# Bidirectional LSTM, fused convolution, and two-direction offset-sampled convolution with normalisation

A Trainium2 kernel in raw Bass, and a series of changes to it. Each change is traced through the code, then its result is given.

The kernel runs a bidirectional LSTM over 64 steps, adds a linear projection to the input, normalises, and evaluates a fused convolution and an offset branch. The sampling phase then runs 64 slots, 32 for each direction `a`, with tiles alternating over `par`. In each slot the GPSIMD engine stages `xc` and `oc`, and TensorE's `project` writes weighted features into PSUM banks 3 to 6 and, for the ninth tap, bank 0, while `dist` writes distances into banks 0 to 2. The scalar engine takes absolute values into `vt` and `v8`, the vector engine clamps them and copies features into `yt`, `product` accumulates in bank 7, and `gather` adds that into the running sums. Counting semaphores such as `d_ready`, `d_read`, `y_ready`, `v_ready` and `out_ready` order every hand-over.

## The inputs

The reference program's inputs, by name, type and shape:

~~~text
x: float32 [8, 32, 64, 64]
L0_conv_W_ih_f: float32 [64, 32]
L0_conv_W_hh_f: float32 [64, 16]
L0_conv_b_ih_f: float32 [64]
L0_conv_b_hh_f: float32 [64]
L0_conv_W_ih_b: float32 [64, 32]
L0_conv_W_hh_b: float32 [64, 16]
L0_conv_b_ih_b: float32 [64]
L0_conv_b_hh_b: float32 [64]
L0_conv_W_lin: float32 [32, 32]
L0_conv_b_lin: float32 [32]
L1_conv_conv_w: float32 [32, 32, 3, 3]
L1_conv_conv_b: float32 [32]
L1_conv_offx_dw_w: float32 [32, 1, 3, 3]
L1_conv_offx_dw_b: float32 [32]
L1_conv_offx_bn_g: float32 [32]
L1_conv_offx_bn_b: float32 [32]
L1_conv_offx_pw_w: float32 [9, 32, 1, 1]
L1_conv_offx_pw_b: float32 [9]
L1_conv_offy_dw_w: float32 [32, 1, 3, 3]
L1_conv_offy_dw_b: float32 [32]
L1_conv_offy_bn_g: float32 [32]
L1_conv_offy_bn_b: float32 [32]
L1_conv_offy_pw_w: float32 [9, 32, 1, 1]
L1_conv_offy_pw_b: float32 [9]
L1_conv_dscx_w: float32 [32, 32, 9]
L1_conv_dscy_w: float32 [32, 32, 9]
L1_conv_fus_w: float32 [32, 96, 1, 1]
L1_conv_fus_bn_g: float32 [32]
L1_conv_fus_bn_b: float32 [32]
~~~

## The kernel

This version passes the check below. Parts that the changes do not touch are left out, as marked.

~~~python
import concourse.bass as bass
from concourse import mybir
from contextlib import ExitStack
F32 = mybir.dt.float32
BF16 = mybir.dt.bfloat16
P = 128
Q = 4
C = 32
S = 64
PIX = S * S
L = 2 * PIX
HID = 16
K = 9
SEQ = 2 * S
DQ = Q * HID
GROUP = 4
NG = S // GROUP
ROWS = 8
CH = ROWS * S
NCH = L // CH
PAD = S + 2
PARTS = 3
ONE_ROW = 3 * C + PARTS * K
NROW = ONE_ROW + 2
HROWS = ROWS // 2
SL = HROWS * S
NSEL = Q * 4 + 2
GN_EPS = 1e-5
BN_EPS = 1e-5
GN1, GN2, BN, BNF = range(4)
(V_BLIN, V_CONVB, V_FG, V_FB, V_G1, V_G2) = range(6)
V_DWB, V_BNG, V_BNB, V_PWB = 6, 8, 10, 12
NVEC = 14
def build(nc, x, wx, whh, wlin, gate_bias, gate_ind, cw, fus, dsc, dwd, pw, dm, vec, avg, sel, pos, out):
    ACT = mybir.ActivationFunctionType
    ALU = mybir.AluOpType
    AX = mybir.AxisListType
    ds = bass.ds
    ctx = ExitStack()
    with ctx:
        def sb(name, shape, dt=F32):
            return ctx.enter_context(nc.sbuf_tensor(name, shape, dt))
        def sem(name):
            return ctx.enter_context(nc.semaphore(name))
# ... lines 45 to 61 left out
        psum = ctx.enter_context(nc.psum_tensor("psum", [P, 8 * CH], F32))
# ... lines 63 to 70 left out
        def region(n):
            nonlocal o
            o += n
            return wide[:, o - n:o]
# ... lines 75 to 98 left out
        o = 0
        wcv = wc[:, :, :].rearrange("p a (k o) -> p a k o", k=K)
        xc = region(2 * SL).rearrange("p (a n) -> p a n", a=2)
        vt = region(2 * 4 * Q * SL).rearrange("p (a k q n) -> p a k q n", a=2, k=4, q=Q)
        v8 = region(2 * 2 * SL).rearrange("p (a q n) -> p a q n", a=2, q=2)
        yt = region(2 * Q * HROWS * P).rearrange("p (a q r m) -> p a q r m", a=2, q=Q, r=HROWS)
        oc = region(SL).bitcast(BF16).rearrange("p (a n) -> p a n", a=2)
        assert o <= 2 * L
        fin = h_y
        of = offs[:, :].bitcast(F32)
        stats_y = of[:, 0:2 * NCH * 6].rearrange("p (n s) -> p n s", s=6)
        cw_s = of[:, 0:K * P].rearrange("p (k m) -> p k m", k=K)
        cwf = of[:, K * P:2 * K * P].rearrange("p (k m) -> p k m", k=K)
        fus_s = of[:, 2 * K * P:2 * K * P + P]
        dmask = seq[0:ONE_ROW + 1, L:L + ONE_ROW + 1].bitcast(BF16).rearrange("p (a n) -> p a n", a=2)
        dwd_s = of[:, L // 2:L // 2 + 2 * K * C].rearrange("p (a k m) -> p a k m", a=2, k=K)
        stats_hy = of[:, L // 2 + 2 * K * C:L // 2 + 2 * K * C + NCH * 6].rearrange("p (n s) -> p n s", s=6)
        ob = [offs[:, a * L:(a + 1) * L] for a in range(2)]
        x_in = [sem(f"x_in{n}") for n in range(4)]; lstm_in = sem("lstm_in"); conv_in = sem("conv_in"); misc_in = sem("misc_in")
        pos_in = sem("pos_in"); dmask_in = sem("dmask_in"); act_turn = sem("act_turn"); stored = sem("stored"); stored_pool = sem("stored_pool")
        mean_in = sem("mean_in"); mean_out = sem("mean_out"); dev_in = sem("dev_in")
        var_out = sem("var_out"); sqrt_in = sem("sqrt_in"); sqrt_out = sem("sqrt_out")
        norm_done = sem("norm_done"); link = sem("link")
        xg_ready = sem("xg_ready"); gb_ready = sem("gb_ready"); gb_zero = sem("gb_zero"); halved = sem("halved")
        gates_ready = [sem(f"gates_ready{b}") for b in range(2)]
        sig_ready = [sem(f"sig_ready{b}") for b in range(2)]
        prod_ready = [sem(f"prod_ready{b}") for b in range(2)]
        c_ready = [sem(f"c_ready{b}") for b in range(2)]
        tc_ready = [sem(f"tc_ready{b}") for b in range(2)]
        h_ready = [sem(f"h_ready{b}") for b in range(2)]
        xst_ready = sem("xst_ready"); x_used = sem("x_used")
        hf_stored = sem("hf_stored"); h_stored = sem("h_stored"); h_last = sem("h_last")
        pool_turn = sem("pool_turn"); pe_turn = sem("pe_turn")
        lin_ready = sem("lin_ready"); x1_ready = sem("x1_ready")
        fuse_mm = sem("fuse_mm"); zeroed = sem("zeroed"); fuse_ev = sem("fuse_ev"); pool_chain = sem("pool_chain")
        pad_zero = sem("pad_zero"); pad_ready = [sem(f"pad_ready{b}") for b in range(2)]
        conv_mm = sem("conv_mm"); conv_ev = sem("conv_ev"); hx_mm = sem("hx_mm"); hx_ev = sem("hx_ev")
        hy_mm = sem("hy_mm"); hy_ev = sem("hy_ev")
        relu_x = sem("relu_x"); relu_y = sem("relu_y")
        off_mm, part1, rest1, part2, rest2, part3 = ([sem(f"{n}{a}") for a in "xy"]
                                                     for n in ("off_mm", "part1", "rest1", "part2", "rest2", "part3"))
        y8_zero = sem("y8_zero"); y8_half = sem("y8_half")
        xc_ready = sem("xc_ready"); oc_ready = sem("oc_ready"); d_ready = sem("d_ready"); d_read = sem("d_read"); v_ready = sem("v_ready")
        y_ready = sem("y_ready"); y_read = sem("y_read"); y8_ready = sem("y8_ready")
        out_ready = sem("out_ready"); out_read = sem("out_read"); fin_relu = sem("fin_relu"); fin_ready = sem("fin_ready")
        def pad_rows(b, row, dy, dx, n):
            return pad[:, b, ds(row + dy, n), dx:dx + S]
        def stream_gates(b, j):
            c0 = (4 * (j // GROUP) + 2 * b) * CH
            return psum[:, c0:c0 + 2 * CH].rearrange("p (g f t) -> p g f t", g=4, f=GROUP)[:, :, j % GROUP]
        UNROLL = 2 * GROUP
        ACT_UNROLL = 2 * UNROLL
        HATS = 9
        def hat_tile(par, i):
            return v8[:, par, :, :] if i == 8 else vt[:, par, i // 2, 2 * (i % 2):2 * (i % 2) + 2, :]
        USES, Y8_USE = 10, 0
        USE_BANK = (0, 1, 2, 0, 1, 2, 0, 1, 2, 1)
        USE_FREE = (-3, 0, -1, 1, 2, 3, 4, 5, 6, 8)
        def hat_use(i):
            return i if i < Y8_USE else i + 1
        Y_BANK, O_BANK = (3, 4, 5, 6), 7
        PAIRS = 5
        NORM_BANK = 7
        KINDS = 3
        ROUNDS = 4
        RC = NCH // ROUNDS
        block = ctx.enter_context(nc.Block())
        def load_x(queue, n, qs):
            b, rows = n // 2, slice((n % 2) * S // 2, (n % 2 + 1) * S // 2)
            for q in qs:
                queue.dma_start(xv[C * q:C * q + C, b, rows], x[2 * q + b, :, rows, :]).then_inc(x_in[n], 16)
        def store_out(queue, c, qs, landed):
            b, h0 = c // 4, 16 * (c % 4)
            for q in qs:
                queue.dma_start(out[2 * q + b, :, h0:h0 + 16, :],
                                fin.rearrange("p (b h w) -> p b h w", b=2, h=S)[C * q:C * q + C, b, h0:h0 + 16]
                                ).then_inc(landed, 16)
# ... lines 176 to 193 left out
        def _(pool):
            chain = [0]
            def step(ins):
                chain[0] += 1
                ins.then_inc(pool_chain, 1)
                pool.wait_ge(pool_chain, chain[0])
            nc.gpsimd.memset(gi_f32, 0.0)
            nc.gpsimd.memset(gb_f32, 0.0).then_inc(gb_zero, 1)
            nc.gpsimd.memset(y8[:, :, :, :, :], 0.0).then_inc(y8_zero, 1)
            nc.gpsimd.memset(cells, 0.0)
            nc.gpsimd.memset(hst, 0.0).then_inc(zeroed, 1)
            nc.gpsimd.nop().then_inc(h_stored, 2)
            def stage_x(rows, rows_b, par):
                nc.gpsimd.tensor_copy(xst[:, par, 0].rearrange("p f (b t) -> p f b t", b=2),
                                      xg[:, :, rows, :].rearrange("p b f t -> p f b t"))
                nc.gpsimd.tensor_copy(xst[:, par, 1, ::-1].rearrange("p f (b t) -> p f b t", b=2),
                                      xg[:, :, rows_b, :].rearrange("p b f t -> p f b t")).then_inc(xst_ready, 1)
            def store_h(rows, rows_b, par, count, stores, staged):
                for b in range(2):
                    pool.wait_ge(h_ready[b], count)
                pool.wait_ge(xst_ready, staged)
                pool.sem_inc(pool_turn, 1)
                tile = hst[:, par * GROUP:(par + 1) * GROUP]
                nc.gpsimd.tensor_copy(hall[0:DQ, rows].rearrange("p f b t -> p f (b t)"), tile[0:DQ]).then_inc(hf_stored, 1)
                pool.wait_ge(hf_stored, stores)
                pool.sem_inc(pool_turn, 1)
                nc.gpsimd.tensor_copy(hall[DQ:P, rows_b].rearrange("p f b t -> p f (b t)"), tile[DQ:P, ::-1]
                                      ).then_inc(h_stored, 1)
            def halve(w, by):
                return nc.gpsimd.tensor_scalar(w, w, by, 1.0, ALU.mult, ALU.mult)
            pool.wait_ge(lstm_in, 16 * 5)
            pool.sem_inc(pool_turn, 1)
            halve(wx_s[:, :, 1:4, :], 0.5)
            halve(whh_s[:, 0, :], 0.5)
            halve(whh_s[:, 1:4, :], 0.25)
            halve(wlin_s, 0.5).then_inc(halved, 1)
            pool.wait_ge(xst_ready, 1)
            stage_x(ds(GROUP, GROUP), ds(S - 2 * GROUP, GROUP), 1)
            with pool.Fori(0, NG // 2 - 1) as it:
                for par in range(2):
                    pool.wait_ge(x_used, it * 2 + (par + 1))
                    pool.wait_ge(h_stored, it * 2 + (par + 2))
                    pool.sem_inc(pool_turn, 1)
                    stage_x(ds(it * (2 * GROUP) + (par + 2) * GROUP, GROUP),
                            ds(it * (-2 * GROUP) + (S - (par + 3) * GROUP), GROUP), par)
# ... lines 239 to 241 left out
            store_h(ds(S - 2 * GROUP, GROUP), ds(GROUP, GROUP), 0, S - GROUP + 1, NG - 1, NG)
            pool.wait_ge(h_stored, 2 + NG - 1)
            pool.wait_ge(x_used, NG)
            nc.gpsimd.memset(pad[:, :, 0:PAD:PAD - 1, :], 0.0).then_inc(pad_zero, 1)
            nc.gpsimd.memset(pad[:, :, 1:1 + S, 0:PAD:PAD - 1], 0.0).then_inc(pad_zero, 1)
            for a in range(2):
                pool.wait_ge(off_mm[a], 2 * ROUNDS)
            def chunk(a, b, r, g, fresh):
                for par in range(2):
                    if not fresh:
                        pool.wait_ge(d_ready, r * (2 * HATS) + (2 * HATS * g + HATS * par - HATS))
                    r4 = ds(r * ROWS + (1 + HROWS * par), HROWS)
                    src = pad[:, b, r4, 1:1 + S] if a == 0 else pad[:, b, 1:1 + S, r4].rearrange("p h w -> p w h")
                    nc.gpsimd.tensor_copy(oc[0:NROW, par, :], offs[0:NROW, ds(r * CH + (a * L + b * PIX + par * SL), SL)]
                                          ).then_inc(oc_ready, 1)
                    nc.gpsimd.tensor_copy(xc[:, par, :].rearrange("p (r n) -> p r n", r=HROWS), src).then_inc(xc_ready, 1)
            pool.wait_ge(pos_in, 32)
            for a in range(2):
                pool.wait_ge(part3[a], 2 * ROUNDS)
            for a in range(2):
                for b in range(2):
                    g0 = a * NCH + b * 8
                    if g0 == 0:
                        chunk(a, b, 0, 0, True)
                    if g0 == NCH:
                        pool.wait_ge(y_ready, Q * 2 * NCH)
                        step(nc.gpsimd.tensor_copy(wc[:, 0, :], wc[:, 1, :]))
                    with pool.Fori(1 if g0 == 0 else 0, 8) as r:
                        chunk(a, b, r, g0, False)
            for c in range(8):
                pool.wait_ge(fin_ready, c + 1)
                store_out(pool, c, (2, 3), stored_pool)
            pool.wait_ge(stored_pool, 16 * 8 * 2)
        @block.scalar
        def _(act):
            for n in range(4):
                load_x(act, n, (2, 3))
            act.dma_start(vecs[:, :], vec).then_inc(misc_in, 16)
            act.dma_start(avgs[:, :, :], avg).then_inc(misc_in, 16)
            act.dma_start(gb_f, gate_bias).then_inc(lstm_in, 16)
            act.wait_ge(gb_zero, 1)
            act.dma_start(gi_b[0:12, :], gate_ind.bitcast(BF16)).then_inc(lstm_in, 16)
            def norm_sqrt(i, n):
                act.wait_ge(sqrt_in, i + 1)
                nc.scalar.activation(nt[:, 3, 0:n], nt[:, 2, 0:n], ACT.Sqrt).then_inc(sqrt_out, 1)
# ... lines 287 to 297 left out
            def gate_functions(b, j, count):
                act.wait_ge(gates_ready[b], count)
                nc.scalar.activation(cells[:, b, 0:4, :], stream_gates(b, j), ACT.Tanh).then_inc(sig_ready[b], 1)
            def cell_tanh(b, count):
                act.wait_ge(c_ready[b], count)
                nc.scalar.activation(tc_[:, b], cells[:, b, 4, :], ACT.Tanh, scale=0.5).then_inc(tc_ready[b], 1)
            def act_step(j, count):
                for b in range(2):
                    gate_functions(b, j, count)
                    cell_tanh(b, count)
# ... lines 308 to 310 left out
            for a in range(2):
                act.wait_ge(fuse_mm, a + 1)
                nc.scalar.activation(wc[:, a, :], ps[a][:, 0:K * C], ACT.Copy, scale=-1.0).then_inc(fuse_ev, 1)
            act.wait_ge(fuse_mm, 3)
            for n in range(3):
                m = min(4, K - 4 * n) * P
                last = nc.scalar.activation(of[:, K * P + 4 * P * n:K * P + 4 * P * n + m], ps[(2, 3, 6)[n]][:, 0:m], ACT.Copy)
            nc.scalar.activation(cbias, ps[6][:, P:P + 1], ACT.Copy).then_inc(fuse_ev, 1)
            norm_sqrt(GN2, 2)
            act.wait_ge(norm_done, GN2 + 1)
# ... lines 321 to 323 left out
            with act.Fori(0, NCH // 2) as it:
                for par in range(2):
                    act.wait_ge(conv_mm, it * 2 + (par + 1))
                    nc.scalar.activation(acc[:, ds(it * (2 * CH) + par * CH, CH)], ps[par][:, :], ACT.Identity,
                                         bias=cbias[:, 0:1]).then_inc(conv_ev, 1)
                    act.wait_ge(hy_mm, it * 2 + (par + 1))
                    nc.scalar.activation(h_y[:, ds(it * (2 * CH) + par * CH, CH)], ps[4 + par][:, :], ACT.Identity,
                                         bias=vecs[:, V_DWB + 1:V_DWB + 2]).then_inc(hy_ev, 1)
            norm_sqrt(BN, 2)
            def relu_image(b):
                v = h_y[:, b * PIX:(b + 1) * PIX]
                nc.scalar.activation(v, v, ACT.Relu, bias=coef[:, BN, 1, 1:2], scale=coef[:, BN, 0, 1:2]
                                     ).then_inc(relu_y, 1)
            def parts_x(rd):
                for ready, done in ((off_mm[0], part1[0]), (rest1[0], part2[0]), (rest2[0], part3[0])):
                    for n in range(2):
                        act.wait_ge(ready, 2 * rd + n + 1)
                        nc.scalar.activation(ob[0][0:ONE_ROW + 1, (RC * rd + 2 * n) * CH:(RC * rd + 2 * n + 2) * CH],
                                             psum[0:ONE_ROW + 1, 2 * n * CH:(2 * n + 2) * CH], ACT.Identity,
                                             bias=vecs[0:ONE_ROW + 1, V_PWB:V_PWB + 1]).then_inc(done, 1)
            act.wait_ge(norm_done, BN + 1)
# ... lines 345 to 347 left out
            for rd in range(1, ROUNDS):
                parts_x(rd)
            act.wait_ge(y8_zero, 1)
            with act.Fori(0, 2 * NCH) as g:
                for par in range(2):
                    act.wait_ge(y8_ready, g * 2 + (par + 1))
                    for e in range(2):
                        half = slice(S * e, S * e + S)
                        last = nc.scalar.activation(y8[half, par, :, e:Q:2, :],
                                                    ps[USE_BANK[Y8_USE]][half, 0:2 * HROWS * C].rearrange(
                                                        "p (r q m) -> p r q m", r=HROWS, q=2), ACT.Copy)
                    last.then_inc(d_read, 1)
                    for i in range(HATS):
                        act.wait_ge(d_ready, g * (2 * HATS) + (par * HATS + i + 1))
                        nc.scalar.activation(hat_tile(par, i), ps[USE_BANK[hat_use(i)]].rearrange("p (q n) -> p q n", q=2),
                                             ACT.Abs).then_inc(d_read, 1)
            norm_sqrt(BNF, 1)
            act.wait_ge(norm_done, BNF + 1)
            for c in range(8):
                v = ds(c * (L // 8), L // 8)
                nc.scalar.activation(fin[:, v], acc[:, v], ACT.Relu, bias=coef[:, BNF, 1, 0:1],
                                     scale=coef[:, BNF, 0, 0:1]).then_inc(fin_relu, 1)
        @block.vector
        def _(dve):
            chain = [0]
            def step(ins):
                chain[0] += 1
                ins.then_inc(link, 1)
                dve.wait_ge(link, chain[0])
            def norm(i, n, eps, gamma, beta):
                v = nc.vector
                m, var = mv[:, 0:n, 0], mv[:, 0:n, 1]
                t = [nt[:, j, 0:n] for j in range(8)]
                sc, sh = coef[:, i, 0, 0:n], coef[:, i, 1, 0:n]
                gm, gv = ps[NORM_BANK][:, 0:n], ps[NORM_BANK][:, 8:8 + n]
                v.tensor_copy(t[0], m).then_inc(mean_in, 1)
                dve.wait_ge(mean_out, i + 1)
# ... lines 385 to 388 left out
                dve.wait_ge(var_out, i + 1)
                v.tensor_scalar(t[2], gv, float(eps), None, ALU.add).then_inc(sqrt_in, 1)
                dve.wait_ge(sqrt_out, i + 1)
                step(v.reciprocal(t[4], t[3]))
# ... lines 393 to 395 left out
                step(v.tensor_tensor(sc, t[4], t[5], ALU.mult))
                if gamma is not None:
                    step(v.tensor_tensor(sc, sc, gamma, ALU.mult))
                step(v.tensor_tensor(t[7], t[6], sc, ALU.mult))
                if beta is None:
                    ins = v.tensor_scalar(sh, t[7], -1.0, None, ALU.mult)
                else:
                    ins = v.tensor_tensor(sh, beta, t[7], ALU.subtract)
                ins.then_inc(norm_done, 1)
                dve.wait_ge(norm_done, i + 1)
            def stats_of(src, b, lo=0, hi=NCH // 2):
                for r in range(lo, hi):
                    n = b * (NCH // 2) + r
                    last = nc.vector.bn_stats(stats[:, n, :], src(b, r))
                return last
            def aggregate(n):
                for j in range(n):
                    k = NCH // n
                    last = nc.vector.bn_aggr(mv[:, j, :], stats[:, j * k:(j + 1) * k, :])
                step(last)
# ... lines 416 to 441 left out
            def cell(b, count):
                dve.wait_ge(sig_ready[b], count)
                nc.vector.scalar_tensor_tensor(prod[:, b].rearrange("p (g n) -> p g n", g=2), cells[:, b, 1:3, :], 1.0,
                                               cells[:, b, 0:5:4, :], ALU.add, ALU.mult).then_inc(prod_ready[b], 1)
                dve.wait_ge(prod_ready[b], count)
                nc.vector.scalar_tensor_tensor(cells[:, b, 4, :], prod[:, b, S:2 * S], 0.5, prod[:, b, 0:S],
                                               ALU.mult, ALU.add).then_inc(c_ready[b], 1)
            def hidden(b, j, count, group=None):
                if group is not None:
                    dve.wait_ge(h_stored, group)
                dve.wait_ge(tc_ready[b], count)
                nc.vector.scalar_tensor_tensor(hst[:, j, b * S:(b + 1) * S], cells[:, b, 3, :], 1.0, tc_[:, b],
                                               ALU.add, ALU.mult).then_inc(h_ready[b], 1)
            def dve_step(j, count, group):
                for b in range(2):
                    cell(b, count)
                    hidden(b, j, count, group if b == 0 and j % GROUP == 0 else None)
# ... lines 459 to 467 left out
            def stats_x1(c):
                dve.wait_ge(x1_ready, 4 + 4 * (c + 1))
                for b in range(2):
                    last = nc.vector.bn_stats(stats[:, b * (NCH // 2) + c, :], flat(xs)(b, c))
                return last
            nc.vector.nop().then_inc(x1_ready, 4)
            for n in range(NCH):
                dve.wait_ge(lin_ready, n + 1)
                for b in range(2):
                    xr = xv[:, b, 4 * n:4 * n + 4, :]
                    nc.vector.scalar_tensor_tensor(
                        xr, ps[4 + n % 2][:, :].rearrange("p (f b t) -> p b f t", f=4, b=2)[:, b],
                        vecs[:, V_BLIN:V_BLIN + 1], xr, ALU.add, ALU.add).then_inc(x1_ready, 1)
                if n % 2 == 0 and n > 0:
                    stats_x1(n // 2 - 1)
            dve.wait_ge(x1_ready, 4 + 2 * NCH)
            step(stats_x1(NCH // 2 - 1))
            aggregate(2)
            norm(GN2, 2, GN_EPS, None, None)
            dve.wait_ge(pad_zero, 2)
            nc.vector.tensor_scalar(pad[:, 0, 1:1 + S, 1:1 + S], xv[:, 0], coef[:, GN2, 0, 0:1],
                                    coef[:, GN2, 1, 0:1], ALU.mult, ALU.add).then_inc(pad_ready[0], 1)
            for n in range(NCH):
                v = h_x[:, n * CH:(n + 1) * CH]
                dve.wait_ge(hx_mm, n + 1)
                nc.vector.tensor_scalar(v, ps[2 + n % 2][:, :], vecs[:, V_DWB:V_DWB + 1], None, ALU.add).then_inc(hx_ev, 1)
                dve.wait_ge(hy_ev, n + 1)
                nc.vector.bn_stats(stats_hy[:, n, :], h_y[:, n * CH:(n + 1) * CH])
                dve.wait_ge(hx_ev, n + 1)
                last = nc.vector.bn_stats(stats[:, n, :], v)
# ... lines 498 to 501 left out
            def relu_round(rd):
                v = h_x[:, rd * RC * CH:(rd + 1) * RC * CH]
                step(nc.vector.tensor_scalar(v, v, coef[:, BN, 0, 0:1], coef[:, BN, 1, 0:1], ALU.mult, ALU.add))
                nc.vector.tensor_scalar(v, v, 0.0, None, ALU.max).then_inc(relu_x, 1)
            def parts_y(rd):
                for ready, done in ((off_mm[1], part1[1]), (rest1[1], part2[1]), (rest2[1], part3[1])):
                    for n in range(2):
                        dve.wait_ge(ready, 2 * rd + n + 1)
                        nc.vector.tensor_scalar(ob[1][0:ONE_ROW + 1, (RC * rd + 2 * n) * CH:(RC * rd + 2 * n + 2) * CH],
                                                psum[0:ONE_ROW + 1, (RC + 2 * n) * CH:(RC + 2 * n + 2) * CH],
                                                vecs[0:ONE_ROW + 1, V_PWB + 1:V_PWB + 2], None, ALU.add).then_inc(done, 1)
            relu_round(0)
            for rd in range(ROUNDS):
                if rd + 1 < ROUNDS:
                    relu_round(rd + 1)
                parts_y(rd)
            nc.vector.nop().then_inc(out_read, 2)
            def hats(r, g, par, between=None):
                for k in range(PAIRS):
                    if k < 2:
                        evac_y(r, g, par, 2 * k)
                    v = v8[:, par] if k == 4 else vt[:, par, k]
                    dve.wait_ge(d_read, r * (2 * USES) + (g * 2 * USES + par * USES + min(2 * k + 2, HATS) + 1))
                    nc.vector.tensor_scalar(v, v, 1.0, 1.0, ALU.min, ALU.subtract).then_inc(v_ready, 1)
                    if k == 2 and between is not None:
                        gather(*between)
            def evac_y(r, g, par, q):
                dve.wait_ge(y_ready, r * (2 * Q) + (g * 2 * Q + par * Q + q + 2))
                nc.vector.tensor_copy(yt[:, par, q:q + 2], psum[:, Y_BANK[q] * CH:(Y_BANK[q] + 2) * CH].rearrange(
                    "p (q r m) -> p q r m", q=2, r=HROWS)).then_inc(y_read, 1)
            def sums_of(a, b, r, par):
                r4 = ds(r * ROWS + HROWS * par, HROWS)
                return accv[:, b, r4, :] if a == 0 else accv[:, b, :, r4].rearrange("p h w -> p w h")
            def gather(a, b, r, par, count, before=None):
                dve.wait_ge(out_ready, count)
                if before is not None:
                    dve.wait_ge(out_read, count + 1)
                v = sums_of(a, b, r, par)
                nc.vector.tensor_tensor(v, ps[O_BANK][:, 0:SL].rearrange("p (r n) -> p r n", r=HROWS), v,
                                        ALU.add).then_inc(out_read, 1)
                if before is not None:
                    slot_stats(*before)
            def slot_stats(b, r, par):
                return nc.vector.bn_stats(stats_y[:, ds(r * 2 + (b * NCH + par), 1), :].rearrange("p o s -> p (o s)"),
                                          sums_of(1, b, r, par))
            dve.wait_ge(part3[0], 2 * ROUNDS)
            for a in range(2):
                for b in range(2):
                    g0 = a * NCH + b * 8
                    def chunk(r, rprev, ahead):
                        if ahead:
                            before = (a, b, rprev, 1, r * 2 + 2 * g0, (b, rprev, 0) if a == 1 else None)
                        elif g0:
                            last = (g0 // 8 - 1) % 2
                            before = ((g0 // 8 - 1) // 2, last, 7, 1, 2 * g0, (last, 7, 0) if g0 > NCH else None)
                        else:
                            before = None
                        hats(r, g0, 0, before)
                        hats(r, g0, 1, (a, b, r, 0, r * 2 + (2 * g0 + 1),
                                        None if a == 0 else (b, rprev, 1) if ahead else (0, 7, 1) if b == 1 else None))
                    chunk(0, None, False)
                    with dve.Fori(1, 8) as r:
                        chunk(r, r - 1, True)
            gather(1, 1, 7, 1, 2 * 2 * NCH, (1, 7, 0))
            dve.wait_ge(out_read, 2 + 2 * 2 * NCH)
# ... lines 567 to 574 left out
        def _(pe):
            mm = nc.tensor.matmul
            def norm_mm(i, n):
                m = avgs[:, 0 if i <= GN2 else 1, :]
                pe.wait_ge(mean_in, i + 1)
                mm(ps[NORM_BANK][:, 0:n], m, nt[:, 0, 0:n], start=True, stop=True).then_inc(mean_out, 1)
                pe.wait_ge(dev_in, i + 1)
                mm(ps[NORM_BANK][:, 8:8 + n], m, nt[:, 1, 0:n], start=True, stop=True).then_inc(var_out, 1)
            pe.wait_ge(misc_in, 32)
            norm_mm(GN1, 2)
# ... lines 585 to 597 left out
            def gates_h(b, j, count):
                pe.wait_ge(h_ready[b], count)
                pe.sem_inc(pe_turn, 1)
                gates = stream_gates(b, j)
                for g in range(4):
                    for d in range(2):
                        half = slice(DQ * d, DQ * d + DQ)
                        last = mm(gates[half, g], whh_s[:, g, half],
                                  hst[:, (j - 1) % UNROLL, b * S:(b + 1) * S], start=False, stop=True,
                                  skip_group_check=True)
                last.then_inc(gates_ready[b], 1)
# ... lines 609 to 614 left out
            def pe_step(j, count, group):
                for b in range(2):
                    gates_h(b, j, count)
                    if group is not None:
                        gates_x(b, j % GROUP, 1 - j // GROUP, group)
# ... lines 620 to 626 left out
            def fuse(t):
                for a in range(2):
                    last = mm(ps[a][:, t * C:(t + 1) * C], dsc_s[:, a, t, :], f23_s[:, a, :], start=(t == 0), stop=(t == K - 1))
                    if t == K - 1:
                        last.then_inc(fuse_mm, 1)
                mm(ps[(2, 3, 6)[t // 4]][:, (t % 4) * P:(t % 4 + 1) * P], cw_s[:, t, :], fus_s, start=(t % 4 == 0),
                   stop=(t % 4 == 3))
# ... lines 634 to 636 left out
            for n in range(NCH):
                pe.wait_ge(x1_ready, 2 * n + 2)
                mm(ps[4 + n % 2], wlin_s, seq[:, n * 4 * SEQ:(n + 1) * 4 * SEQ], start=True, stop=True).then_inc(lin_ready, 1)
                if 1 <= n <= K:
                    fuse(n - 1)
            mm(ps[6][:, P:P + 1], fus_s, vecs[:, V_CONVB:V_CONVB + 1], start=False, stop=True).then_inc(fuse_mm, 1)
            norm_mm(GN2, 2)
            pe.wait_ge(fuse_ev, 3)
# ... lines 645 to 665 left out
            for rd in range(ROUNDS):
# ... lines 667 to 669 left out
                for n in range(RC):
                    if rd > 0 and n % 2 == 0:
                        for a in range(2):
                            pe.wait_ge(part3[a], 2 * rd - 2 + n // 2 + 1)
                    r0 = slice((n0 + n) * ROWS, (n0 + n + 1) * ROWS)
                    for a in range(2):
                        for q in range(Q):
                            at = (q + a + 1) % Q
                            rows = slice(C * at, C * at + C)
                            rhs = hv[0][rows, b, r0, :] if a == 0 else hv[1][rows, b, :, r0].rearrange("p h w -> p w h")
                            last = mm(ps[RC * a + n][C * q:C * q + C, :], pws[rows, a, :], rhs, start=True, stop=True)
                        if n % 2 == 1:
                            last.then_inc(off_mm[a], 1)
                for m, (ready, done) in enumerate(((part1, rest1), (part2, rest2))):
                    for n in range(RC):
                        for a in range(2):
                            if n % 2 == 0:
                                pe.wait_ge(ready[a], 2 * rd + n // 2 + 1)
                            last = mm(ps[RC * a + n][0:ONE_ROW + 1, :], dmask[:, m, :],
                                      ob[a][0:ONE_ROW + 1, (RC * rd + n) * CH:(RC * rd + n + 1) * CH],
                                      start=False, stop=True, skip_group_check=True)
                            if n % 2 == 1:
                                last.then_inc(done[a], 1)
            COLUMN_TILES = [slice(C * j, C * j + C) for j in range(4)]
            def free_bank(s, slots, u):
                if not (isinstance(s, int) and (s + slots) * USES + USE_FREE[u] <= 0):
                    pe.wait_ge(d_read, s * USES + (slots * USES + USE_FREE[u]))
            def dist(s, slots, par, i):
                free_bank(s, slots, hat_use(i))
                bank = ps[USE_BANK[hat_use(i)]]
                for e in range(2):
                    k = 4 * Q + e if i == 8 else 4 * (2 * (i % 2) + e) + i // 2
                    for c in COLUMN_TILES:
                        last = mm(bank[c, e * SL:(e + 1) * SL], sels[:, k, c], oc[0:NROW, par, :],
                                  start=(e == 0), stop=(e == 1))
                last.then_inc(d_ready, 1)
            def project(s, slots, par):
                if not (isinstance(s, int) and s + slots < 1):
                    pe.wait_ge(y_read, s * 2 + slots * 2)
                free_bank(s, slots, Y8_USE)
                for r in range(HROWS):
                    pair = (0, 1) if r < 2 else (2, 3)
                    if r == 2:
                        pe.wait_ge(y8_half, s + (slots + 1))
                    for r8 in (r * 2 % HROWS, r * 2 % HROWS + 1):
                        for q in pair:
                            c, e = slice(C * q, C * q + C), q % 2
                            at = (2 * r8 + q // 2) * C
                            last = mm(ps[USE_BANK[Y8_USE]][S * e:S * e + S, at:at + C], xc[c, par, r8 * S:(r8 + 1) * S],
                                      wcv[c, 0, 8, :], start=(r8 == 0 and q < 2), stop=True, skip_group_check=True)
                        if r8 == HROWS - 1:
                            last.then_inc(y8_half if r < 2 else y8_ready, 1)
                    for e in range(2):
                        for q in range(Q):
                            c = slice(C * q, C * q + C)
                            last = mm(ps[Y_BANK[q]][S * e:S * e + S, r * P:(r + 1) * P], xc[c, par, r * S:(r + 1) * S],
                                      wcv[c, 0, e:8:2, :], start=(r == 0), stop=(r == HROWS - 1))
                            if e == 1 and r == HROWS - 1:
                                last.then_inc(y_ready, 1)
            GROUPS = HROWS * 5
            GROUPS_AFTER = (0, 2, 2, 3, 2, 3, 2, 3, 3, 0)
            def product(s, slots, par, group):
                k, r = group // HROWS, group % HROWS
                if group == 0:
                    pe.wait_ge(y_read, s * 2 + (slots + 1) * 2)
                    pe.wait_ge(out_read, s + (slots + 2))
                if r == 0:
                    pe.wait_ge(v_ready, s * PAIRS + (slots * PAIRS + k + 1))
                    if k == 4:
                        pe.wait_ge(d_read, s * USES + (slots * USES + Y8_USE + 1))
                cols = slice(r * S, (r + 1) * S)
                for q in range(Q):
                    w, v = ((y8[:, par, r, q, :], v8[:, par, q // 2, cols]) if k == 4 else
                            (yt[:, par, q, r, k * C:(k + 1) * C], vt[:, par, k, q, cols]))
                    last = mm(ps[O_BANK][C * q:C * q + C, cols], w, v, start=(group == 0), stop=(group == GROUPS - 1))
                if group == GROUPS - 1:
                    last.then_inc(out_ready, 1)
            def slot(s, slots, par, ahead):
                nslots = 0 if slots is None else slots + 1
                if ahead:
                    pe.wait_ge(xc_ready, s + (nslots + 1))
                    pe.wait_ge(oc_ready, s + (nslots + 1))
                    project(s, nslots, 1 - par)
                for u in range(USES):
                    if ahead and u != Y8_USE:
                        dist(s, nslots, 1 - par, u - 1)
                    if slots is not None:
                        g0 = sum(GROUPS_AFTER[:u])
                        for group in range(g0, g0 + GROUPS_AFTER[u]):
                            product(s, slots, par, group)
            pe.wait_ge(pos_in, 32)
            for a in range(2):
                pe.wait_ge(part3[a], 2 * ROUNDS)
            slot(0, None, 1, True)
            with pe.Fori(0, 2 * NCH - 1) as g:
                for par in range(2):
                    slot(g * 2, par, par, True)
            slot(4 * NCH - 2, 0, 0, True)
            slot(4 * NCH - 2, 1, 1, False)
            norm_mm(BNF, 1)
def layout(inputs):
# ... lines 771 to 851 left out
    pos = np.tile(np.arange(S), L // S)[None].astype(f)
# ... lines 853 to 855 left out
def kernel(**inputs):
# ... lines 857 to 862 left out
    for name, a in layout(inputs).items():
        a = _np.ascontiguousarray(a)
        arrays[f"in_{name}_dram"] = a
        args[name] = nc.dram_tensor(f"in_{name}_dram", a.shape, _mybir.dt.from_np(a.dtype), kind="ExternalInput").ap()
    args["fus"] = (args["fus"], args.pop("f23"))
    out = nc.dram_tensor("out_0_dram", (2 * Q, C, S, S), _mybir.dt.float32, kind="ExternalOutput").ap()
# ... lines 869 to 872 left out
~~~

## The check

Each version is built for the chip and then run in the instruction-level simulator with its race detector on. The run must end, and the outputs must be finite and agree with the reference within bounds. A version can fail by a data race (a PSUM bank conflict among them), a semaphore race, a deadlock, NaN or inf, wrong values, a read of memory that it has not written, or a refusal by the build. The simulator fills memory that was never written with NaN and refuses most reads of bytes that still belong to an earlier tile.

## Change 1, to the kernel above

~~~diff
--- before.py
+++ after.py
@@ -139,7 +139,7 @@
                                                      for n in ("off_mm", "part1", "rest1", "part2", "rest2", "part3"))
         y8_zero = sem("y8_zero"); y8_half = sem("y8_half")
         xc_ready = sem("xc_ready"); oc_ready = sem("oc_ready"); d_ready = sem("d_ready"); d_read = sem("d_read"); v_ready = sem("v_ready")
-        y_ready = sem("y_ready"); y_read = sem("y_read"); y8_ready = sem("y8_ready")
+        y_ready = sem("y_ready"); y_read_a = sem("y_read_a"); y_read_v = sem("y_read_v"); y8_ready = sem("y8_ready")
         out_ready = sem("out_ready"); out_read = sem("out_read"); fin_relu = sem("fin_relu"); fin_ready = sem("fin_ready")
         def pad_rows(b, row, dy, dx, n):
             return pad[:, b, ds(row + dy, n), dx:dx + S]
@@ -361,6 +361,10 @@
                         act.wait_ge(d_ready, g * (2 * HATS) + (par * HATS + i + 1))
                         nc.scalar.activation(hat_tile(par, i), ps[USE_BANK[hat_use(i)]].rearrange("p (q n) -> p q n", q=2),
                                              ACT.Abs).then_inc(d_read, 1)
+                        if i == 0:
+                            act.wait_ge(y_ready, g * (2 * Q) + (par * Q + 1))
+                            nc.scalar.activation(yt[:, par, 0, :, :], ps[Y_BANK[0]].rearrange("p (r m) -> p r m", r=HROWS),
+                                                 ACT.Copy).then_inc(y_read_a, 1)
             norm_sqrt(BNF, 1)
             act.wait_ge(norm_done, BNF + 1)
             for c in range(8):
@@ -517,18 +521,18 @@
                 parts_y(rd)
             nc.vector.nop().then_inc(out_read, 2)
             def hats(r, g, par, between=None):
-                for k in range(PAIRS):
-                    if k < 2:
-                        evac_y(r, g, par, 2 * k)
-                    v = v8[:, par] if k == 4 else vt[:, par, k]
-                    dve.wait_ge(d_read, r * (2 * USES) + (g * 2 * USES + par * USES + min(2 * k + 2, HATS) + 1))
+                for i in range(HATS):
+                    if i in (0, 1, 3):
+                        evac_y(r, g, par, (0, 1, 3).index(i) + 1)
+                    v = hat_tile(par, i)
+                    dve.wait_ge(d_read, r * (2 * USES) + (g * 2 * USES + par * USES + hat_use(i) + 1))
                     nc.vector.tensor_scalar(v, v, 1.0, 1.0, ALU.min, ALU.subtract).then_inc(v_ready, 1)
-                    if k == 2 and between is not None:
+                    if i == 6 and between is not None:
                         gather(*between)
             def evac_y(r, g, par, q):
-                dve.wait_ge(y_ready, r * (2 * Q) + (g * 2 * Q + par * Q + q + 2))
-                nc.vector.tensor_copy(yt[:, par, q:q + 2], psum[:, Y_BANK[q] * CH:(Y_BANK[q] + 2) * CH].rearrange(
-                    "p (q r m) -> p q r m", q=2, r=HROWS)).then_inc(y_read, 1)
+                dve.wait_ge(y_ready, r * (2 * Q) + (g * 2 * Q + par * Q + q + 1))
+                nc.vector.tensor_copy(yt[:, par, q, :, :], ps[Y_BANK[q]].rearrange("p (r m) -> p r m", r=HROWS)
+                                      ).then_inc(y_read_v, 1)
             def sums_of(a, b, r, par):
                 r4 = ds(r * ROWS + HROWS * par, HROWS)
                 return accv[:, b, r4, :] if a == 0 else accv[:, b, :, r4].rearrange("p h w -> p w h")
@@ -705,7 +709,8 @@
                 last.then_inc(d_ready, 1)
             def project(s, slots, par):
                 if not (isinstance(s, int) and s + slots < 1):
-                    pe.wait_ge(y_read, s * 2 + slots * 2)
+                    pe.wait_ge(y_read_a, s + slots)
+                    pe.wait_ge(y_read_v, s * (Q - 1) + slots * (Q - 1))
                 free_bank(s, slots, Y8_USE)
                 for r in range(HROWS):
                     pair = (0, 1) if r < 2 else (2, 3)
@@ -731,10 +736,11 @@
             def product(s, slots, par, group):
                 k, r = group // HROWS, group % HROWS
                 if group == 0:
-                    pe.wait_ge(y_read, s * 2 + (slots + 1) * 2)
+                    pe.wait_ge(y_read_a, s + (slots + 1))
+                    pe.wait_ge(y_read_v, s * (Q - 1) + (slots + 1) * (Q - 1))
                     pe.wait_ge(out_read, s + (slots + 2))
                 if r == 0:
-                    pe.wait_ge(v_ready, s * PAIRS + (slots * PAIRS + k + 1))
+                    pe.wait_ge(v_ready, s * HATS + (slots * HATS + min(2 * k + 2, HATS)))
                     if k == 4:
                         pe.wait_ge(d_read, s * USES + (slots * USES + Y8_USE + 1))
                 cols = slice(r * S, (r + 1) * S)
~~~

The change moves the Y_BANK[0] copy into yt to the scalar engine, has the vector engine copy the other three banks singly and clamp hats per tile, and splits y_read into y_read_a and y_read_v. Two things are to be checked: whether the y_read_a and y_read_v counts in project and product cover all four copies, and whether product's v_ready count covers every hat tile it reads.

Per slot, `project` raises `y_ready` four times, for q = 0 to 3 in turn, and matmuls complete in program order. In slot s the scalar engine waits for 4s + 1, copies bank 3 and raises `y_read_a` once. The vector engine waits for 4s + q + 1 with q = 1, 2, 3 and raises `y_read_v` three times. `product` waits for s + 1 and 3(s + 1), so all four copies stand in `yt`; `project` waits for s and 3s, so the banks are emptied before they are rewritten. The scalar write into `yt[:, par, 0, :, :]` also follows the reads of slot s - 2, since PE issues that `product` before the `project` whose `y_ready` is awaited.

The vector engine clamps tiles i = 0 to 8 in order, each after `d_read` reaches 10s + i + 2, and raises `v_ready` once per tile. `product` at k below 4 reads tiles 2k and 2k + 1 and waits for 9s + 2k + 2. At k = 4 it reads tile 8 and waits for 9s + 9. Every tile is clamped before it is read.

Verdict: it passes the check.

Result: the version passed the check.

## Change 2, on top of change 1

~~~diff
--- before.py
+++ after.py
@@ -137,7 +137,7 @@
         relu_x = sem("relu_x"); relu_y = sem("relu_y")
         off_mm, part1, rest1, part2, rest2, part3 = ([sem(f"{n}{a}") for a in "xy"]
                                                      for n in ("off_mm", "part1", "rest1", "part2", "rest2", "part3"))
-        y8_zero = sem("y8_zero"); y8_half = sem("y8_half")
+        y8_zero = sem("y8_zero")
         xc_ready = sem("xc_ready"); oc_ready = sem("oc_ready"); d_ready = sem("d_ready"); d_read = sem("d_read"); v_ready = sem("v_ready")
         y_ready = sem("y_ready"); y_read_a = sem("y_read_a"); y_read_v = sem("y_read_v"); y8_ready = sem("y8_ready")
         out_ready = sem("out_ready"); out_read = sem("out_read"); fin_relu = sem("fin_relu"); fin_ready = sem("fin_ready")
@@ -157,7 +157,6 @@
         def hat_use(i):
             return i if i < Y8_USE else i + 1
         Y_BANK, O_BANK = (3, 4, 5, 6), 7
-        PAIRS = 5
         NORM_BANK = 7
         KINDS = 3
         ROUNDS = 4
@@ -264,7 +263,7 @@
                     if g0 == 0:
                         chunk(a, b, 0, 0, True)
                     if g0 == NCH:
-                        pool.wait_ge(y_ready, Q * 2 * NCH)
+                        pool.wait_ge(y8_ready, 2 * NCH)
                         step(nc.gpsimd.tensor_copy(wc[:, 0, :], wc[:, 1, :]))
                     with pool.Fori(1 if g0 == 0 else 0, 8) as r:
                         chunk(a, b, r, g0, False)
@@ -713,23 +712,20 @@
                     pe.wait_ge(y_read_v, s * (Q - 1) + slots * (Q - 1))
                 free_bank(s, slots, Y8_USE)
                 for r in range(HROWS):
-                    pair = (0, 1) if r < 2 else (2, 3)
-                    if r == 2:
-                        pe.wait_ge(y8_half, s + (slots + 1))
-                    for r8 in (r * 2 % HROWS, r * 2 % HROWS + 1):
+                    x_r = xc[:, par, r * S:(r + 1) * S]
+                    for pair in ((0, 1), (2, 3)):
                         for q in pair:
                             c, e = slice(C * q, C * q + C), q % 2
-                            at = (2 * r8 + q // 2) * C
-                            last = mm(ps[USE_BANK[Y8_USE]][S * e:S * e + S, at:at + C], xc[c, par, r8 * S:(r8 + 1) * S],
-                                      wcv[c, 0, 8, :], start=(r8 == 0 and q < 2), stop=True, skip_group_check=True)
-                        if r8 == HROWS - 1:
-                            last.then_inc(y8_half if r < 2 else y8_ready, 1)
-                    for e in range(2):
-                        for q in range(Q):
+                            at = (2 * r + q // 2) * C
+                            last = mm(ps[USE_BANK[Y8_USE]][S * e:S * e + S, at:at + C], x_r[c], wcv[c, 0, 8, :],
+                                      start=(r == 0 and q < 2), stop=True, skip_group_check=True)
+                        if r == HROWS - 1 and pair == (2, 3):
+                            last.then_inc(y8_ready, 1)
+                        for q, e in ((pair[0], 0), (pair[1], 1), (pair[0], 1), (pair[1], 0)):
                             c = slice(C * q, C * q + C)
-                            last = mm(ps[Y_BANK[q]][S * e:S * e + S, r * P:(r + 1) * P], xc[c, par, r * S:(r + 1) * S],
-                                      wcv[c, 0, e:8:2, :], start=(r == 0), stop=(r == HROWS - 1))
-                            if e == 1 and r == HROWS - 1:
+                            last = mm(ps[Y_BANK[q]][S * e:S * e + S, r * P:(r + 1) * P], x_r[c], wcv[c, 0, e:8:2, :],
+                                      start=(r == 0), stop=(r == HROWS - 1))
+                            if e == 1 - q % 2 and r == HROWS - 1:
                                 last.then_inc(y_ready, 1)
             GROUPS = HROWS * 5
             GROUPS_AFTER = (0, 2, 2, 3, 2, 3, 2, 3, 3, 0)
~~~

The change reorders project's matmuls by row and pair, removes y8_half and PAIRS, and makes the pool's wc copy wait on y8_ready. Two things are to be checked: whether matmuls from different row tiles into the USE_BANK[Y8_USE] bank stay apart without y8_half, and whether every matmul reading the old wc[:, 0, :] has finished when y8_ready reaches 2 * NCH.

The y8 matmul for `q` takes its stationary operand `x_r[c]` from partitions 32q to 32q + 31, so each q is its own row tile. It writes partitions `S * e:S * e + S` of bank 0 with `e = q % 2`, so q = 0 and q = 2 both write partitions 0 to 63, at r = 0 in columns 0 to 31 and 32 to 63. Between them stand the q = 1 matmul and four `Y_BANK` matmuls, and no wait: `free_bank` is passed once, before the loop. The Trainium skill's page "PSUM — Partial Sum Buffer" states that writes from different row tiles of one tiling mode into one bank and quadrant collide on trn2 and that software must synchronise them. Program order alone does not, so these two collide.

`y8_ready` is raised on the q = 3 matmul at r = 3, and four matmuls after it still read `wcv[c, 0, e:8:2, :]`. The count reaches `2 * NCH` = 32 in slot 31, where the pool may overwrite `wc[:, 0, :]` beneath them. That is a second fault; the bank collision comes first, in slot 0.

Verdict: it fails with a data race.

Result: the version failed with a data race.

~~~text
PsumBankConflict: PSUM bank conflict (core 0): PE WRITE(psum) and the earlier PE WRITE(psum) both use PSUM bank 0, partitions 0-31, and nothing orders them: the earlier instruction is PE instruction #3379 and engine PE is only synchronized with PE instructions through #3378. PSUM collision: two Tensor Engine matmuls from different row tiles (stationary operands at SBUF partitions 0 and 64, tiling mode 32x64) write the same PSUM bank quadrant (partitions 0-63 and 0-63) without ordering. The PE array runs different row tiles of one tiling mode concurrently; on trn2 this is NRT error 1004 (PSUM_COLLISION) at 4 or more fp32 columns per matmul and silently wrong sums at 1-2 columns. Order the two with a semaphore wait, or put them on different banks. (neuron-cc's scheduler fences such pairs, in a pass concourse does not run; Tile serializes the accesses to each PSUM bank.)
[cut]
~~~

## Change 3, on top of change 1

~~~diff
--- before.py
+++ after.py
@@ -157,7 +157,6 @@
         def hat_use(i):
             return i if i < Y8_USE else i + 1
         Y_BANK, O_BANK = (3, 4, 5, 6), 7
-        PAIRS = 5
         NORM_BANK = 7
         KINDS = 3
         ROUNDS = 4
@@ -264,7 +263,7 @@
                     if g0 == 0:
                         chunk(a, b, 0, 0, True)
                     if g0 == NCH:
-                        pool.wait_ge(y_ready, Q * 2 * NCH)
+                        pool.wait_ge(y8_ready, 2 * NCH)
                         step(nc.gpsimd.tensor_copy(wc[:, 0, :], wc[:, 1, :]))
                     with pool.Fori(1 if g0 == 0 else 0, 8) as r:
                         chunk(a, b, r, g0, False)
~~~

The change deletes the constant PAIRS and makes the pool's copy of wc[:, 1, :] over wc[:, 0, :] wait for y8_ready at 2 * NCH instead of y_ready at Q * 2 * NCH. Two things are to be checked: whether every project matmul reading the old wc[:, 0, :] has completed when y8_ready reaches that count, and whether no remaining code names PAIRS.

`y8_ready` is raised once per slot, in `project` at r = 3, on the q = 3 matmul with r8 = 3. Slots 0 to 31 serve a = 0, so `2 * NCH` = 32 is reached by that matmul of slot 31. Still at r = 3, the loops `for e in range(2):` and `for q in range(Q):` then issue eight more matmuls whose moving operand is `wcv[c, 0, e:8:2, :]`, taps 0 to 7 of `wc[:, 0, :]`. The Trainium skill's page "TensorE: Matmul & The Clock Gate" has matmuls complete in program order, so the count vouches for matmuls up to the increment and for none behind it. The pool's last `chunk` before the copy asks only for `d_ready` at 270, the distances of slots 0 to 29. So the copy can overwrite all nine taps while those eight matmuls still read taps 0 to 7.

In the version it starts from, `hats` runs over `range(HATS)` and `product` counts `slots * HATS`; the printed code names `PAIRS` only in its assignment. Deleting it is harmless; the unordered write to `wc` remains.

Verdict: it fails with a data race.

Result: the version failed with a data race.

~~~text
RaceCondition: Single-core race (core 0)
WRITE(wc) without proper synchronization with prior op READ(wc) which is PE instruction #9539, but this WRITE is only synchronized with PE instructions through #9538.
Prior Instruction I-5213 :  PE Matmult out=[dt.float32@psum_set+1920:[[4096, 64], [1, 128]]] in=[dt.float32@wc_set:[[576, 32], [64, 4], [1, 32]], dt.float32@wide_set+448:[[16384, 32], [1, 64]]] start_tensor_calc=False stop_tensor_calc=True tile_size=(32, 64) tile_position=(0, 0) 
Current Instruction I-356 :  PL TensorCopy wait:S[y8_ready]>=32 out=[dt.float32@wc_set:[[576, 128], [1, 288]]] in=[dt.float32@wc_set+288:[[576, 128], [1, 288]]]  update:S[pool_chain]++1
~~~

## Change 4, to the kernel above

~~~diff
--- before.py
+++ after.py
@@ -264,7 +264,7 @@
                     if g0 == 0:
                         chunk(a, b, 0, 0, True)
                     if g0 == NCH:
-                        pool.wait_ge(y_ready, Q * 2 * NCH)
+                        pool.wait_ge(y8_ready, 2 * NCH)
                         step(nc.gpsimd.tensor_copy(wc[:, 0, :], wc[:, 1, :]))
                     with pool.Fori(1 if g0 == 0 else 0, 8) as r:
                         chunk(a, b, r, g0, False)
~~~

The change makes the pool engine's copy of wc[:, 1, :] over wc[:, 0, :] wait for y8_ready at 2 * NCH instead of y_ready at Q * 2 * NCH. Two things are to be checked: whether xc_ready keeps the first a = 1 project behind that copy, and whether the last a = 0 project has finished reading wcv when y8_ready reaches 2 * NCH.

The a = 0 chunks raise `xc_ready` 32 times: 16 calls of `chunk`, two values of `par` each. The 33rd increment comes from the first a = 1 chunk, which the pool issues after the copy, and `step` makes the pool wait on `pool_chain` for the copy's completion. For slot 32 PE waits on `xc_ready` at `s + (nslots + 1)` = 33 before `project`, so that `project` reads the new weights. This side holds.

`y8_ready` rises once per slot, on the q = 3 matmul with r8 = 3 at r = 3, so `2 * NCH` = 32 is reached inside `project` of slot 31. Behind that matmul, still at r = 3, the loops over `e` and `q` issue eight matmuls reading `wcv[c, 0, e:8:2, :]`. By the Trainium skill's page "TensorE: Matmul & The Clock Gate" matmuls complete in program order, so a count raised on an earlier matmul says nothing of these eight. No other wait holds the pool back: its slot 31 chunk needs only `d_ready` at 270. The copy can overwrite `wc[:, 0, :]` while a = 0 still reads it.

Verdict: it fails with a data race.

Result: the version failed with a data race.

~~~text
RaceCondition: Single-core race (core 0)
WRITE(wc) without proper synchronization with prior op READ(wc) which is PE instruction #9539, but this WRITE is only synchronized with PE instructions through #9538.
Prior Instruction I-4960 :  PE Matmult out=[dt.float32@psum_set+1920:[[4096, 64], [1, 128]]] in=[dt.float32@wc_set:[[576, 32], [64, 4], [1, 32]], dt.float32@wide_set+448:[[16384, 32], [1, 64]]] start_tensor_calc=False stop_tensor_calc=True tile_size=(32, 64) tile_position=(0, 0) 
Current Instruction I-356 :  PL TensorCopy wait:S[y8_ready]>=32 out=[dt.float32@wc_set:[[576, 128], [1, 288]]] in=[dt.float32@wc_set+288:[[576, 128], [1, 288]]]  update:S[pool_chain]++1
~~~
